# A change to a kernel

A Trainium2 kernel in raw Bass. Each change is traced through the code before it is run; then its result is given, and at the end why.

## The inputs

From the reference program:

~~~python
kernel_name = 'mk_gnn_resnorm_d1_gnn_r64_d28176'
_drawn_inputs = setup_inputs
def setup_inputs(seed: int=0):
    np.random.seed(seed)
    _w = jnp.asarray
    def _rec_inputs():
        import jax
        import jax.numpy as jnp
        _gk = jax.random.key(seed)
        x = -0.000202 + 1 * jax.random.normal(jax.random.fold_in(_gk, 1), (100000, 64), jnp.float32)
        src = jax.random.randint(jax.random.fold_in(_gk, 2), (50000,), 0, 100000, jnp.int32)
        dst = jnp.minimum((100000 * jax.random.uniform(jax.random.fold_in(_gk, 3), (50000,)) ** 2.0).astype(jnp.int32), 99999)
        _o = jnp.argsort(dst, stable=True)
        src = src[_o]
        dst = dst[_o]
        edge_attr_16 = -5.3897e-05 + 0.999841 * jax.random.normal(jax.random.fold_in(_gk, 12), (50000, 16), jnp.float32)
        return (x, src, dst, edge_attr_16)
    x, src, dst, edge_attr_16 = _rec_inputs()
    def _L0_gnn_setup():
        import jax, jax.numpy as jnp
        import numpy as np
        N_NODES = 100000
        N_EDGES = 25000
        D_IN = 64
        D_OUT = 64
        D_EDGE = 16
        NEG_SLOPE = 0.01
        LN_EPS = 1e-05
        key = jax.random.key(seed)
        ks = jax.random.split(key, 8)
        x = jax.random.normal(ks[0], (N_NODES, D_IN), dtype=jnp.float32)
        edge_attr = jax.random.normal(ks[1], (N_EDGES, D_EDGE), dtype=jnp.float32)
        W1 = jax.random.normal(ks[2], (D_OUT, D_IN + D_EDGE), dtype=jnp.float32) * 0.1
        W2 = jax.random.normal(ks[3], (D_OUT, D_IN), dtype=jnp.float32) * 0.1
        att_l = jax.random.normal(ks[4], (D_OUT,), dtype=jnp.float32) * 0.1
        att_r = jax.random.normal(ks[5], (D_IN,), dtype=jnp.float32) * 0.1
        bias = jnp.zeros((D_OUT,), dtype=jnp.float32)
        ln_gamma = jnp.ones((D_OUT,), dtype=jnp.float32)
        ln_beta = jnp.zeros((D_OUT,), dtype=jnp.float32)
        src = jax.random.randint(ks[6], (N_EDGES,), 0, N_NODES)
        dst = jax.random.randint(ks[7], (N_EDGES,), 0, N_NODES)
        return {'x': x, 'edge_attr': edge_attr, 'W1': W1, 'W2': W2, 'att_l': att_l, 'att_r': att_r, 'bias': bias, 'ln_gamma': ln_gamma, 'ln_beta': ln_beta, 'src': src, 'dst': dst}
    _L0_gnn_all = _L0_gnn_setup()
    _L0_gnn_in = {k: v for k, v in _L0_gnn_all.items() if k in ('W1', 'W2', 'att_l', 'att_r', 'bias', 'ln_gamma', 'ln_beta')}
    del _L0_gnn_all
    return {'x': x, 'src': src, 'dst': dst, 'edge_attr_16': edge_attr_16, 'L0_gnn_W1': _L0_gnn_in['W1'], 'L0_gnn_W2': _L0_gnn_in['W2'], 'L0_gnn_att_l': _L0_gnn_in['att_l'], 'L0_gnn_att_r': _L0_gnn_in['att_r'], 'L0_gnn_bias': _L0_gnn_in['bias'], 'L0_gnn_ln_gamma': _L0_gnn_in['ln_gamma'], 'L0_gnn_ln_beta': _L0_gnn_in['ln_beta']}
def setup_inputs(seed=0):
    import zlib
    import numpy as np
    out = dict(_drawn_inputs(seed))
    spreads = {'L0_gnn_bias': (0.0, 0.1), 'L0_gnn_ln_gamma': (1.0, 0.2), 'L0_gnn_ln_beta': (0.0, 0.1)}
    factors = {}
    for name, (base, spread) in spreads.items():
        noise = np.random.default_rng([zlib.crc32(name.encode()), seed]).standard_normal(out[name].shape)
        drawn = base * np.exp(spread * noise) if base else spread * noise
        out[name] = jnp.asarray(drawn.astype(out[name].dtype))
    for name, factor in factors.items():
        out[name] = (out[name] * factor).astype(out[name].dtype)
    return out
~~~

## The kernel

This version passes the check below. Parts that the changes do not touch are left out, as marked.

~~~python
import concourse.bass as bass
from concourse import mybir
from contextlib import ExitStack
def gnn_resnorm(nc, x, src, dst, edge_attr, W1, W2, att_l, att_r, bias, gamma, beta, out):
    f32, i32, i16 = mybir.dt.float32, mybir.dt.int32, mybir.dt.int16
    ALU, ACT, AX = mybir.AluOpType, mybir.ActivationFunctionType, mybir.AxisListType.X
    P = 128
    NODES, D = x.shape
    EDGES, DE = edge_attr.shape
    E1 = D + 1
    G = 2 * D + 1
    EPS, SLOPE = 1e-5, 0.01
    BIG = 1e30
    TINY = 1e-32
    FAR = 1 << 20
    EP, EW, BK, KB = 98, 512, 128, 4
    NB = EP * KB
    REST = EDGES - (EP - 1) * EW
    assert 0 < REST <= EW and EW == BK * KB
    EBITS = 9
    NW, NBITS = 782, 10
    assert P * NW >= NODES and NW < 1 << NBITS
    TN, TILES = 52, 15
    TW = TN * TILES
    EXTRA = NODES - P * TW
    XP = EXTRA // 4
    assert XP * 4 == EXTRA and XP <= P
    QN = TN // 4
    QUADS = TW // 4 + 1
    SIZES = (20, 32) + (TN,) * 13 + (28, 24)
    assert sum(SIZES) == TW
    TL = [(P, sum(SIZES[:i]), n) for i, n in enumerate(SIZES)]
    TL.append((XP, TW, 4))
    NT, AHEAD = len(TL), 3
    ROWS_V = {NT - 3: 16, NT - 2: 0}
    ROOTS = {i: [(max(TL[i][2] - 18, TL[i][2] // 2), i + 1)] for i in range(AHEAD, NT - 4)}
    ROOTS[NT - 4] = [(18, NT - 3), (40, NT - 2)]
    ROOTS[NT - 3] = [(0, NT - 1)]
    def windows_of(b, n):
        return sum(16 * (TL[i][2] // 4) for i in range(b, n, 3))
    XN, XTILES = 26, 14
    TX, TXTILES = 16, 26
    XC0 = XN * XTILES
    assert XC0 + TX * TXTILES == TW
    X_ENDS, X_PAIR, X_CAT, X_LAST, X_NODE = 8, 3, 4, 1, 10
    TXC = TX // 8
    NXC = TXC * TXTILES
    HALO = 3
    SB = BK + HALO
    HROWS = NB * SB + 4
    RING = 260
    ZONE = 204
    ROUNDS = [(k, b0, b1, lo) for k in range(KB - 1) for b0, b1, lo in ((0, 32, 0), (32, 64, 32), (64, 98, 64))]
    ROUNDS += [(KB - 1, b0, b1, lo) for b0, b1, lo in ((0, 32, 0), (32, 64, 32), (64, 82, 64), (82, 92, 64),
                                                       (92, 98, 64))]
    CHUNKS = []
    CHUNKS_OF = []
    for k, b0, b1, lo in ROUNDS:
        cuts = [b0, b1] if b1 - b0 <= 18 else [b0, (b0 + b1) // 2, b1]
        CHUNKS_OF.append(range(len(CHUNKS), len(CHUNKS) + len(cuts) - 1))
        CHUNKS += [(EP * k + a, EP * k + z) for a, z in zip(cuts, cuts[1:])]
    UNITS = [(k, b, min(b + 3, EP)) for k in range(KB) for b in range(0, EP, 3)]
    PERK = len(UNITS) // KB
    GROUPS = [(k, u, min(u + 2, PERK)) for k in range(KB) for u in range(0, PERK, 2)]
    NG = len(GROUPS)
    def unit_of(g):
        return (g // EP) * PERK + (g % EP) // 3
    def units_in(n):
        k, u0, u1 = GROUPS[n]
        return range(k * PERK + u0, k * PERK + u1)
    def blocks_in(n):
        us = [UNITS[u] for u in units_in(n)]
        return us[0][0], us[0][1], us[-1][2]
    SA = 78
    NJ, NZ = KB * SA, NB - KB * SA
    WAIT, JOIN, LATE = NG - 7, NG - 4, NG - 2
    assert blocks_in(JOIN - 1) == (KB - 1, SA - 6, SA) and NZ <= P
    ROUNDS_AT = {}
    for r, (k, b0, b1, lo) in enumerate(ROUNDS):
        n = min(n for n in range(NG) if blocks_in(n)[0] == k and blocks_in(n)[2] > b0)
        ROUNDS_AT.setdefault(n, []).append(r)
    assert sorted(ROUNDS_AT)[-3:] == [WAIT, JOIN, LATE] and all(ROUNDS[r][1] >= SA for r in ROUNDS_AT[JOIN])
    CH = 2000
    NCH = EDGES // CH
    assert NCH * CH == EDGES
    WORDS = 2 + DE
    SC_, SG, SN = 392, 28, 14
    SREST = EDGES - (P - 1) * SC_
    ranked = nc.dram_tensor("ranked_edges", (EDGES, WORDS), i32).ap()
    end_rows = nc.dram_tensor("end_rows", (EP * 3 * EW, 2), f32).ap()
    rank_pairs = nc.dram_tensor("rank_pairs", (HALO + EP * EW + 2 * EW, 2), f32).ap()
    node_slot = nc.dram_tensor("node_slot", (P * NW, 1), f32).ap()
    node_ar = nc.dram_tensor("node_ar", (P * NW, 1), f32).ap()
    ar_rows = nc.dram_tensor("ar_rows", (P * 4 * EW, 1), f32).ap()
    rank_ar = nc.dram_tensor("rank_ar", (EP * EW + 2 * EW, 1), f32).ap()
    slots = nc.dram_tensor("slot_rows", (HROWS, D), f32).ap()
    halo_rows = nc.dram_tensor("halo_rows", (NZ, HALO), i32).ap()
    attr_rows = nc.dram_tensor("attr_rows", (EP * EW, DE), f32).ap()
    ctx = ExitStack()
    with ctx:
        def sb(name, shape, dt=f32):
            return ctx.enter_context(nc.sbuf_tensor(name, shape, dt))
        def sem(name):
            return ctx.enter_context(nc.semaphore(name))
        def sems(name, n):
            return [sem(f"{name}{b}") for b in range(n)]
# ... lines 107 to 118 left out
        w65 = sb("w65", [E1, G])
# ... lines 120 to 125 left out
        sm = sb("sm", [P, 16])
# ... lines 127 to 133 left out
        ce = sb("ce", [P, 17, 514])
# ... lines 135 to 153 left out
        AW = EW // 2 * DE
        nu, nm0, nm1 = (home[:, b * NW:(b + 1) * NW] for b in range(3))
        nmask = [home[:, AW + b * (NW // 2):AW + (b + 1) * (NW // 2)].bitcast(i16) for b in range(NBITS)]
        NA = AW + NBITS * (NW // 2)
        nv = arn = home[:, NA:NA + NW]
        assert 3 * NW <= AW
        WR, WS = 5, 4
# ... lines 161 to 171 left out
        prod = sb("prod", [P, 18, D])
# ... lines 173 to 175 left out
        EMS, XPS = 69, 140
        em32 = [flat[0:EP, EMS * E1 + b * EW:EMS * E1 + (b + 1) * EW].bitcast(i32) for b in range(EBITS)]
        xp = [flat[:, XPS * E1 + b * TX * D:XPS * E1 + (b + 1) * TX * D] for b in range(3)]
        XT = XPS * E1 + 3 * TX * D
        xt2 = [flat[:, XT + b * 512:XT + (b + 1) * 512] for b in range(2)]
        assert EMS * E1 + EBITS * EW <= XPS * E1 and XT + 1024 <= ZONE * E1
        arx = sb("arx", [P, TW + 4])
        st = [sb(f"st{b}", [P, 2, 6]) for b in range(2)]
        nslot = sb("nslot", [P, QUADS * 4])
        qidx = sb("qidx", [P, QUADS], i32)
        qmask = sb("qmask", [P, 9 * QUADS], i16)
        BN = 3
        bn = [prod[:, :, :].rearrange("p n f -> p (n f)")[:, b * TN * 3:(b + 1) * TN * 3].rearrange(
            "p (q w) -> p q w", w=6) for b in range(BN)]
        def by_node(i, np_, nj):
            return bn[i % BN][0:np_, 0:nj // 2, :].rearrange("p q (h w) -> p (q h) w", h=2)
        FN = 4
        fin = [arx[:, b * 3 * TN:(b + 1) * 3 * TN].rearrange("p (k n) -> p k n", n=TN) for b in range(FN)]
        psA = ctx.enter_context(nc.psum_tensor("psA", [P, 2, 512], f32))
        psG = [ctx.enter_context(nc.psum_tensor(f"psG{b}", [P, 2, 512], f32)) for b in range(2)]
        psT = ctx.enter_context(nc.psum_tensor("psT", [P, 2, 512], f32))
        numbers_i = prod[:, :, :].rearrange("p n f -> p (n f)")[:, 0:784].bitcast(i32)
        wide, wider = ce[:, 13, 0:EP], ce[:, 14, 0:EW]
        chain = ce[0:E1, 0:4, 0:NB]
        tops, run = (ce[0:E1, k, 0:NB + 1] for k in (4, 5))
        tlast, joined = (ce[0:E1, k, 0:NB] for k in (6, 14))
        halo = arx[0:SA, 0:KB * HALO * D].rearrange("p (k h f) -> p k h f", h=HALO, f=D)
        fixed = prod[0:SA, KB * HALO:KB * HALO + KB, :]
        fixedz = prod[0:NZ, KB * HALO + KB, :]
        haloz = yard[0:NZ, 4620:4620 + HALO * D].rearrange("p (h f) -> p h f", f=D)
        fixsq = yard[0:NZ, 3840:3840 + KB * E1].rearrange("p (q f) -> p q f", f=E1)
        def spreadp(q, n):
            return psT[0:E1, q, 130:130 + n]
        def fixg(b):
            return psT[0:SA, b, 162:162 + 2 * G].rearrange("p (j w) -> p j w", w=G)
        fixgz = psT[0:NZ, 0, 0:G]
        by_two = qmask[:, 0:2 * QUADS].rearrange("p (q j) -> p q j", j=2)
        by_one = qmask[:, 2 * QUADS:5 * QUADS].rearrange("p (q j) -> p q j", j=3)
        none = qmask[:, 5 * QUADS:9 * QUADS]
        HT = 8
        def two_of(off, nq):
            return psT[:, 0, off // 2:off // 2 + 2 * nq].bitcast(i32).rearrange("p (q j) -> p q j", j=2)
        def one_of(off, nq):
            a = 3 * (off % (HT * TN)) // 4
            return psG[1][:, off // (HT * TN), a:a + 3 * nq].bitcast(i32).rearrange("p (q j) -> p q j", j=3)
        def pnone(off, nj):
            return psA[:, off // (9 * TN), off % (9 * TN):off % (9 * TN) + nj].bitcast(i32)
# ... lines 223 to 253 left out
        s_v = sem("s_v")
# ... lines 255 to 315 left out
        GS = 20
# ... lines 317 to 332 left out
        s_hw = sems("s_hw", 3)
# ... lines 334 to 337 left out
        s_fin = sem("s_fin")
        s_fmm = sem("s_fmm")
        s_fsq = sem("s_fsq")
        s_fdev = sem("s_fdev")
        s_fu = sem("s_fu")
# ... lines 343 to 358 left out
        def unsorted(eng):
            eng.wait_ge(s_flag, 1)
            return eng.If(eng.value_load(flagi[0:1, 0:1]) > 0)
        def over(row, n, width=D):
            return row.unsqueeze(1).broadcast_to([row.shape[0], n, width])
        def along(cols, width=D):
            return cols.unsqueeze(2).broadcast_to([cols.shape[0], cols.shape[1], width])
        def cut(n, size):
            return [slice(a, min(a + size, n)) for a in range(0, n, size)]
        def quarter(a):
            return a[:, 0:EW].rearrange("p (k e) -> p k e", e=BK)
        def ring(a, z):
            a0 = a % RING
            return xs[:, a0:a0 + z - a, :]
        def gview(n):
            k, b0, b1 = blocks_in(n)
            banks = (b1 - b0 + 2) // 3
            j = min(3, b1 - b0)
            return psG[n % 2][:, 0:banks, 0:3 * G].rearrange("p b (j w) -> p b j w", w=G)[:, :, 0:j, :], banks, j
        def tile_rows(t, i):
            if i == TILES:
                return t[P * TW:NODES, :].rearrange("(p n) f -> p n f", n=4)
            return t[0:P * TW, :].rearrange("(p n) f -> p n f", p=P)[:, i * TN:(i + 1) * TN, :]
        def node_rows(t, i):
            np_, off, nj = TL[i]
            if off == TW:
                return tile_rows(t, TILES)
            return t[0:P * TW, :].rearrange("(p n) f -> p n f", p=P)[:, off:off + nj, :]
        def part(t, i):
            return t[0:TL[i][0], 0:TL[i][2], :]
        def x_for_tensor(eng, t):
            c = XC0 + t * TX
            eng.dma_start(xp[t % 3], x[0:P * TW, :].rearrange("(p n) f -> p n f", p=P)[:, c:c + TX, :].rearrange(
                "p n f -> p (n f)")).then_inc(s_xp[t % 3], 16)
# ... lines 393 to 395 left out
        def _(sp):
            def edges(to, a, s):
                with nc.allow_non_contiguous_dma(reason="rows of the edge layout"):
                    sp.dma_start(to[0:EP - 2], a[0:(EP - 2) * EW].rearrange("(p c) ... -> p c ...", p=EP - 2)
                                 ).then_inc(s, 16)
                    sp.dma_start(to[EP - 2:EP - 1], a[(EP - 2) * EW:(EP - 1) * EW].rearrange(
                        "(p c) ... -> p c ...", p=1)).then_inc(s, 16)
                    sp.dma_start(to[EP - 1:EP, 0:REST], a[(EP - 1) * EW:EDGES].rearrange("(p c) ... -> p c ...", p=1)
                                 ).then_inc(s, 16)
            def neighbours(a, s):
                with nc.allow_non_contiguous_dma(reason="one number for each partition"):
                    sp.dma_start(dsti[1:EP - 1, 0:1], a[EW - 1:(EP - 2) * EW:EW, :]).then_inc(s, 16)
                    sp.dma_start(dsti[EP - 1:EP, 0:1], a[(EP - 1) * EW - 1:(EP - 1) * EW, :]).then_inc(s, 16)
                    sp.dma_start(dsti[0:EP - 2, EW + 1:EW + 2], a[EW:(EP - 2) * EW + 1:EW, :]).then_inc(s, 16)
                    sp.dma_start(dsti[EP - 2:EP - 1, EW + 1:EW + 2], a[(EP - 1) * EW:(EP - 1) * EW + 1, :]
                                 ).then_inc(s, 16)
# ... lines 412 to 425 left out
                def halves(to, a):
                    with nc.allow_non_contiguous_dma(reason="edges in rows of 392"):
                        sp.dma_start(to[0:P - 1], a[0:(P - 1) * SC_].rearrange("(p c) ... -> p c ...", p=P - 1)
                                     ).then_inc(s_fload, 16)
                        sp.dma_start(to[P - 1:P, 0:SREST], a[(P - 1) * SC_:EDGES].rearrange(
                            "(p c) ... -> p c ...", p=1)).then_inc(s_fload, 16)
# ... lines 432 to 435 left out
                def chunk(k):
                    sp.dma_start(rowi, dst[bass.ds(k * CH, CH)].unsqueeze(0).broadcast_to([P, CH])).then_inc(s_row, 16)
# ... lines 438 to 446 left out
            def early(b):
                sp.dma_start(xe[b % 3], x[0:P * TW, :].rearrange("(p n) f -> p n f", p=P)[:, b * XN:(b + 1) * XN, :]
                             ).then_inc(s_xe[b % 3], 16)
# ... lines 450 to 499 left out
            def x_rows(i):
                sp.dma_start(part(xt[i % 3], i), node_rows(x, i)).then_inc(s_x[i % 3], 16)
# ... lines 502 to 504 left out
            for n in range(NG):
                k, b0, b1 = blocks_in(n)
                _, banks, j = gview(n)
                sp.wait_ge(s_u, n + 1)
                sp.dma_start(slot_of[k, HALO:SB, b0:b1, :],
                             rowsu[n % 3][:, 0:banks, 0:j, :].rearrange("p b j f -> p (b j) f")
                             ).then_inc(s_hw[n % 3], 16)
                if n == 8:
                    sp.wait_ge(s_halo, 1)
                    sp.dma_start(halo_rows.rearrange("(p k) h -> p (k h)", k=KB),
                                 hidx[SA:EP, :, :].rearrange("p k h -> p (k h)")).then_inc(s_hz, 16)
                    sp.wait_ge(s_hz, 16)
                    with nc.allow_non_contiguous_dma(reason="three numbers for each partition"):
                        sp.dma_start(hidz[:, :], halo_rows[:, :]).then_inc(s_hz, 16)
                if n == JOIN - 1:
                    for b in range(3):
                        sp.wait_ge(s_hw[b], 16 * len(range(b, JOIN, 3)))
                    sp.wait_ge(s_fu, 1)
                    sp.dma_start(slots[0:NJ * SB, :].rearrange("(q p s) f -> s p q f", q=KB, s=SB)[HALO], fixed
                                 ).then_inc(s_fa, 16)
            for b in range(3):
                sp.wait_ge(s_hw[b], 16 * len(range(b, NG, 3)))
            sp.wait_ge(s_fu, 2)
            late = slots[NJ * SB:NB * SB, :].rearrange("(q s) f -> q s f", s=SB)
            sp.dma_start(late[:, HALO, :], fixedz).then_inc(s_fz, 16)
            sp.wait_ge(s_hg, 16 * KB * HALO)
            sp.dma_start(slots[0:NJ * SB, :].rearrange("(p k s) f -> p k s f", k=KB, s=SB)[:, :, 0:HALO, :], halo
                         ).then_inc(s_fw, 16)
            sp.wait_ge(s_hgz, 16 * HALO)
            sp.dma_start(late[:, 0:HALO, :], haloz).then_inc(s_fw, 16)
            for i in range(NT):
                if i + 3 < NT:
# ... lines 537 to 539 left out
                if i in ROWS_V:
                    sp.wait_ge(s_yv, sorted(ROWS_V).index(i) + 1)
                if i >= WS:
                    sp.wait_ge(s_st[i % WS], 16 * (i // WS))
                sp.dma_start(node_rows(out, i), part(wt[i % WR], i)).then_inc(s_st[i % WS], 16)
            for b in range(WS):
                sp.wait_ge(s_st[b], 16 * len(range(b, NT, WS)))
        @block.gpsimd
        def _(pool):
# ... lines 549 to 584 left out
            def window(to, table, numbers, s):
                gp.indirect_dma_start(to, None, table, bass.IndirectOffsetOnAxis(ap=numbers, axis=0)).then_inc(s, 16)
            def end_windows():
                pool.wait_ge(s_zero, 16 * 12)
                pool.wait_ge(s_ridx, 1)
                pool.wait_ge(s_prow, 16)
                window(pairwin[0:EP, :], end_rows[:, :], smi[0:EP, 3:4], s_pwin)
            def rank_rows():
                pool.wait_ge(s_flat, 16)
                pool.wait_ge(s_rowx, 1)
                window(rowwin, rank_pairs[:, :], smi[:, 8:9], s_rwin)
            def node_windows():
                pool.wait_ge(s_nidx, 1)
                window(nodewin, rank_pairs[:, :], smi[:, 9:10], s_nwin)
            def halo_windows():
                for k in range(KB):
                    window(hwin[:, k, :, :].rearrange("p h w -> p (h w)"), rank_pairs[:, :], smi[0:EP, 4 + k:5 + k], s_hwin)
            def ar_windows():
                pool.wait_ge(s_arrow, 16)
                window(arwin, ar_rows[:, :], smi[:, 10:11], s_awin)
            def edge_windows():
                pool.wait_ge(s_rar, 16)
                window(er0[:, 0:EW + 1], rank_ar[:, :], smi[0:EP, 0:1], s_ewin)
            AT = {31: end_windows, 46: rank_rows, 54: node_windows, 62: halo_windows, 121: ar_windows, 135: edge_windows}
            assert max(AT) < ZONE
            pool.wait_ge(s_srcb, 1)
            for c, (a, z) in enumerate(CHUNKS):
                for g in range(a, z):
# ... lines 613 to 619 left out
                    if g == ZONE:
                        pool.wait_ge(s_er, 1)
                    if g >= RING and (g == RING or unit_of(g - RING) != unit_of(g - RING - 1)):
                        pool.wait_ge(s_mm1, unit_of(g - RING) + 1)
                    gp.indirect_dma_start(xs[:, g % RING, 0:D], None, x[:, :], bass.IndirectOffsetOnAxis(
                        ap=srcb[:, g:g + 1], axis=0)).then_inc(s_gs[c % GS], 16)
            for b in range(3):
                pool.wait_ge(s_hw[b], 16 * len(range(b, JOIN, 3)))
            pool.wait_ge(s_fa, 16)
            pool.wait_ge(s_halo, 1)
            for k in range(KB):
                for h in range(HALO):
                    window(halo[:, k, h, :], slots[0:NJ * SB, :], hidx[0:SA, k, h:h + 1], s_hg)
            for b in range(3):
                pool.wait_ge(s_hw[b], 16 * len(range(b, NG, 3)))
            pool.wait_ge(s_fz, 16)
            pool.wait_ge(s_hz, 32)
            for h in range(HALO):
                window(haloz[:, h, :], slots[:, :], hidz[:, h:h + 1], s_hgz)
            pool.wait_ge(s_fw, 32)
# ... lines 640 to 653 left out
        def _(act):
            A = nc.scalar
            def deviation(out_, total_, bias_):
                return A.activation(out_, total_, ACT.Sqrt, scale=1.0 / D, bias=bias_)
            tiny_bias = sc[:, 6:7]
# ... lines 659 to 666 left out
            def transposed(n):
                for k in range(next_xc[0], next_xc[0] + n):
                    act.wait_ge(s_xtp, k + 1)
                    if k >= 2:
                        act.wait_ge(s_xm, k - 1)
                    A.copy(xt2[k % 2], psA[:, k % 2, :]).then_inc(s_xt, 1)
                    if k % TXC == TXC - 1 and k // TXC + 3 < TXTILES:
                        x_for_tensor(act, k // TXC + 3)
                next_xc[0] += n
# ... lines 676 to 687 left out
            act.wait_ge(s_bv, 1)
            deviation(sc[:, 1:2], sc[:, 1:2], eps[:, :]).then_inc(s_bd, 1)
            transposed(X_CAT)
            act.wait_ge(s_cat, 1)
# ... lines 692 to 728 left out
            def weights(r):
                k, b0, b1, lo = ROUNDS[r]
                act.wait_ge(s_z, r + 1)
                if r:
                    act.wait_ge(s_wtr, r)
                A.activation(quarter(m0)[lo:b1, k, :], quarter(v_)[lo:b1, k, :], ACT.Exp).then_inc(s_ex, 1)
            def run_exps(n, c0, c1):
                act.wait_ge(s_cx, n)
                A.activation(chain[:, 0:4, c0:c1], chain[:, 0:4, c0:c1], ACT.Exp).then_inc(s_cm, 1)
            def out_of_blocks(u):
                k, b0, b1 = UNITS[u]
                act.wait_ge(s_mm1, u + 1)
                if u >= 3:
                    act.wait_ge(s_mm2, u - 2)
                A.copy(agg[u % 3][:, 0:(b1 - b0) * BK], psA[0:E1, u % 2, 0:(b1 - b0) * BK]).then_inc(s_agg, 1)
                act.wait_ge(s_agg, u + 1)
                A.copy(ends[0:E1, :, :].rearrange("p t (b k) -> p k b t", k=KB)[:, k, b0:b1, :],
                       agg[u % 3][:, 0:(b1 - b0) * BK].rearrange("p (b s) -> p b s", s=BK)[:, :, 0:BK:BK - 1]
                       ).then_inc(s_ft, 1)
            def squares(n):
                g, banks, j = gview(n)
                act.wait_ge(s_mm2, units_in(n)[-1] + 1)
                if n >= 2:
                    act.wait_ge(s_g, n - 1)
                for b in range(banks):
                    for i in range(j):
                        ins = A.activation(sqr[n % 2][:, b, i, :], g[:, b, i, D:G], ACT.Square,
                                           accum_out=st[n % 2][:, 0, b * j + i:b * j + i + 1])
                ins.then_inc(s_sq, 1)
            def roots(n):
                w = gview(n)[1] * gview(n)[2]
                act.wait_ge(s_sq, n + 1)
                deviation(st[n % 2][:, 0, 0:w], st[n % 2][:, 0, 0:w], tiny_bias).then_inc(s_dev, 1)
            for n in range(NG + 2):
                if n == JOIN:
                    run_exps(1, 0, NJ)
                for r in ROUNDS_AT.get(n, ()):
                    weights(r)
                if n < NG:
                    for u in units_in(n):
                        out_of_blocks(u)
                if 0 <= n - 1 < NG:
                    squares(n - 1)
                    roots(n - 1)
                if n == JOIN + 1:
                    act.wait_ge(s_fmm, 1)
                    for q in range(KB):
                        ins = A.activation(fixsq[0:SA, q, :], fixg(q // 2)[:, q % 2, D:G], ACT.Square,
                                           accum_out=sm[0:SA, 4 + q:5 + q])
                    ins.then_inc(s_fsq, 1)
                    act.wait_ge(s_fsq, 1)
                    deviation(sm[0:SA, 4:8], sm[0:SA, 4:8], tiny_bias[0:SA, :]).then_inc(s_fdev, 1)
            run_exps(2, NJ, NB)
            act.wait_ge(s_fmm, 2)
            A.activation(fixsq[0:NZ, 0, :], fixgz[:, D:G], ACT.Square, accum_out=sm[0:NZ, 12:13]).then_inc(s_fsq, 1)
            act.wait_ge(s_fsq, 2)
            deviation(sm[0:NZ, 12:13], sm[0:NZ, 12:13], tiny_bias[0:NZ, :]).then_inc(s_fdev, 1)
            act.wait_ge(s_quad, 1)
            act.wait_ge(s_fu, 2)
            A.copy(psT[:, 0, 0:2 * QUADS].bitcast(i32), qmask[:, 0:2 * QUADS])
            for b, (q0, q1) in enumerate(((0, HT * QN), (HT * QN, QUADS))):
                A.copy(psG[1][:, b, 0:3 * (q1 - q0)].bitcast(i32), qmask[:, 2 * QUADS + 3 * q0:2 * QUADS + 3 * q1])
            A.copy(psA[:, 0, 0:9 * TN].bitcast(i32), none[:, 0:9 * TN])
            A.copy(psA[:, 1, 0:6 * TN + 4].bitcast(i32), none[:, 9 * TN:4 * QUADS]).then_inc(s_qm, 1)
            def root(i):
                np_, off, nj = TL[i]
                act.wait_ge(s_bn, i + 1)
                deviation(fin[i % FN][0:np_, 0, 0:nj], by_node(i, np_, nj)[:, :, 2], eps[0:np_, :]).then_inc(s_sd, 1)
            def apply(i, j0, j1):
                np_, off, nj = TL[i]
                act.wait_ge(s_rb, i + 1)
                for j in range(j0, j1):
                    ins = A.activation(wt[i % WR][0:np_, j, :], wt[i % WR][0:np_, j, :], ACT.Identity,
                                       bias=fin[i % FN][0:np_, 2, j:j + 1], scale=fin[i % FN][0:np_, 1, j:j + 1])
                if j1 == ROWS_V.get(i, nj):
                    ins.then_inc(s_y, 1)
# ... lines 805 to 818 left out
        def _(pe):
            T = nc.tensor
            pe.wait_ge(s_const, 2)
            pe.wait_ge(s_bad, 1)
            T.matmul(psT[:, 0, 0:1], ones[0:EP, :], flag[0:EP, :], start=True, stop=True).then_inc(s_badp, 1)
            pe.wait_ge(s_srcf, 1)
            for k in range(KB):
                ins = T.transpose(psT[:, 1, k * EP:(k + 1) * EP], t1[:, k * BK:(k + 1) * BK], ident[0:EP, 0:EP])
            ins.then_inc(s_srct, 1)
            pe.wait_ge(s_cum, 1)
            T.matmul(psT[0:EP, 0, 1:2], tri[:, :], cum[:, EW - 1:EW], start=True, stop=True).then_inc(s_rps, 1)
            pe.wait_ge(s_lr, 1)
            pe.wait_ge(s_srcb, 1)
# ... lines 832 to 835 left out
            def node_products(k):
                pe.wait_ge(s_xt, k + 1)
                for j in range(4):
                    c = k * 8 + 2 * j
                    ins = T.matmul(psG[0][:, 1, c:c + 2], xt2[k % 2][:, j * P:(j + 1) * P], att2[:, :], start=True, stop=True)
                ins.then_inc(s_xm, 1)
# ... lines 842 to 859 left out
            T.matmul(psG[0][:, 0, 0:D + DE], alrep[:, :], w1[:, :], start=True, stop=True)
            T.matmul(psG[0][0:D, 0, BK:BK + D], w2[:, :], centre[:, :], start=True, stop=True).then_inc(s_wps, 1)
            transposes(X_CAT)
            pe.wait_ge(s_pwin, 16)
# ... lines 864 to 871 left out
            pe.wait_ge(s_last, 1)
            T.matmul(psT[:, 0, 0:EP], ones[0:EP, :], diag[:, 0, 0:EP], start=True, stop=True).then_inc(s_lastp, 1)
            transposes(X_NODE - X_LAST)
            pe.wait_ge(s_w65, 1)
# ... lines 876 to 887 left out
            def scores(r):
                k, b0, b1, lo = ROUNDS[r]
                pe.wait_ge(s_el, r + 1)
                T.transpose(psT[0:b1, 0, 0:BK], elb[:, k * EP:k * EP + b1], ident[:, :]).then_inc(s_elt, 1)
                pe.wait_ge(s_ex, r + 1)
                if r:
                    pe.wait_ge(s_wb, r)
                T.transpose(psT[:, 1, 0:b1 - lo], quarter(m0)[lo:b1, k, :], ident[lo:b1, lo:b1]).then_inc(s_wtr, 1)
            def sums(u):
                k, b0, b1 = UNITS[u]
                pe.wait_ge(s_l, u + 1)
                if u >= 2:
                    pe.wait_ge(s_agg, u - 1)
                for j in range(b1 - b0):
                    ins = T.matmul(psA[0:E1, u % 2, j * BK:(j + 1) * BK], xs[:, (k * EP + b0 + j) % RING, :],
                                   hotw[u % 4][:, j, :], start=True, stop=True)
                ins.then_inc(s_mm1, 1)
            def through_weights(n):
                if n >= 2:
                    pe.wait_ge(s_g, n - 1)
                for i, u in enumerate(units_in(n)):
                    k, b0, b1 = UNITS[u]
                    pe.wait_ge(s_agg, u + 1)
                    for j in range(b1 - b0):
                        ins = T.matmul(psG[n % 2][:, i, j * G:(j + 1) * G], agg[u % 3][:, j * BK:(j + 1) * BK],
                                       w65[:, :], start=True, stop=True)
                    ins.then_inc(s_mm2, 1)
            def to_all(n, rows_, c0, c1):
                pe.wait_ge(s_cd, n)
                for q in range(2):
                    ins = T.matmul(spreadp(q, c1 - c0), ones[0:rows_, 0:E1], diag[0:rows_, q, c0:c1], start=True, stop=True)
                ins.then_inc(s_cp, 1)
            for n in range(NG + 1):
                if n == JOIN:
                    to_all(1, SA, 0, NJ)
                if n == LATE:
                    pe.wait_ge(s_fsq, 1)
                for r in ROUNDS_AT.get(n, ()):
                    scores(r)
                if n < NG:
                    for u in units_in(n):
                        sums(u)
                if n == LATE + 1:
                    to_all(2, EP, NJ, NB)
                if n:
                    through_weights(n - 1)
                if n == JOIN + 1:
                    pe.wait_ge(s_fin, 1)
                    for q in range(KB):
                        ins = T.matmul(fixg(q // 2)[:, q % 2, :], joined[:, q * SA:(q + 1) * SA], w65[:, :],
                                       start=True, stop=True)
                    ins.then_inc(s_fmm, 1)
            pe.wait_ge(s_fin, 2)
            T.matmul(fixgz, joined[:, NJ:NB], w65[:, :], start=True, stop=True).then_inc(s_fmm, 1)
        @block.vector
        def _(dve):
            V = nc.vector
            count = [0]
            def step(ins):
                ins.then_inc(s_v, 1)
                count[0] += 1
                dve.wait_ge(s_v, count[0])
            def done(ins, s, value):
                ins.then_inc(s, 1)
                dve.wait_ge(s, value)
# ... lines 953 to 970 left out
                def then(ins):
                    dve.drain()
# ... lines 973 to 1062 left out
            step(V.tensor_copy(w65[0:D, D:2 * D], psG[0][0:D, 0, BK:BK + D]))
            V.tensor_tensor(w65[:, 0:D], w65[:, D:2 * D], grow[0:E1, :], ALU.mult).then_inc(s_w65, 1)
            def feature_terms(h, parts):
                for c in parts:
                    a = attr[h][:, c, :]
                    step(V.tensor_tensor(a, a, over(vrow[0:EP, D:D + DE], c.stop - c.start, DE), ALU.mult))
                    V.tensor_reduce(ze[:, h * (EW // 2) + c.start:h * (EW // 2) + c.stop], a, AX, ALU.add)
            terms = cut(EW // 2, 32)
            next_x = [0]
            def node_scores(n):
                for b in range(next_x[0], next_x[0] + n):
                    dve.wait_ge(s_xe[b % 3], 16 * (b // 3 + 1))
                    for c in cut(XN, 7):
                        ins = V.tensor_tensor(xe[b % 3][:, c, :], xe[b % 3][:, c, :], over(arow, c.stop - c.start),
                                              ALU.mult)
                    step(ins)
                    V.tensor_reduce(arx[:, b * XN:(b + 1) * XN], xe[b % 3], AX, ALU.add).then_inc(s_xeu, 1)
                next_x[0] += n
# ... lines 1081 to 1087 left out
            next_c, prod_read = [0], [0]
            def source_scores(n, prod=prod):
                for c in range(next_c[0], next_c[0] + n):
                    a, z = CHUNKS[c]
# ... lines 1092 to 1096 left out
                    step(ins)
                    V.tensor_reduce(elb[:, a:z], prod[:, 0:z - a, :], AX, ALU.add).then_inc(s_v, 1)
                    count[0] += 1
                    prod_read[0] = count[0]
# ... lines 1101 to 1123 left out
            def spread(q, cols):
                return V.tensor_tensor(diag[:, q, :].rearrange("p (k b) -> p k b", b=EP), over(ident[0:EP, 0:EP], KB, EP),
                                       along(cols, EP), ALU.mult)
# ... lines 1127 to 1168 left out
            dve.wait_ge(s_hwin, 16 * KB)
            V.tensor_scalar(hidx[:, :, :], hwin[:, :, :, 1], -1.0, float(HALO), ALU.add, ALU.max).then_inc(s_halo, 1)
            dve.wait_ge(s_pp, 1)
            for q in range(2):
# ... lines 1173 to 1189 left out
            def scores(r):
                k, b0, b1, lo = ROUNDS[r]
                if next_c[0] <= CHUNKS_OF[r][-1]:
                    source_scores(CHUNKS_OF[r][-1] + 1 - next_c[0])
                dve.wait_ge(s_v, prod_read[0])
                V.tensor_copy(blk[:, 29:30], blk[:, 28:29]).then_inc(s_el, 1)
                z, f, m = (quarter(a)[lo:b1, k, :] for a in (v_, t1, u_))
                q = slice(k * BK, (k + 1) * BK)
                q1 = slice(k * BK + 1, (k + 1) * BK + 1)
                dve.wait_ge(s_elt, r + 1)
                step(V.tensor_tensor(z, psT[lo:b1, 0, 0:BK], quarter(ze)[lo:b1, k, :], ALU.add))
                step(V.scalar_tensor_tensor(z, z, SLOPE, z, ALU.mult, ALU.max))
                step(V.tensor_tensor_scan(f, pf[lo:b1, q], z, -BIG, ALU.add, ALU.max))
                step(V.tensor_tensor_scan(m[:, ::-1], pf[lo:b1, q1][:, ::-1], f[:, ::-1], -BIG, ALU.add, ALU.max))
                V.tensor_tensor(z, z, m, ALU.subtract).then_inc(s_z, 1)
            def weights(r):
                k, b0, b1, lo = ROUNDS[r]
                dve.wait_ge(s_wtr, r + 1)
                done(V.tensor_copy(wb[:, k * EP + b0:k * EP + b1], psT[:, 1, b0 - lo:b1 - lo]), s_wb, r + 1)
            def places(u):
                k, b0, b1 = UNITS[u]
                if u >= 4:
                    dve.wait_ge(s_mm1, u - 3)
                for j in range(b1 - b0):
                    g = k * EP + b0 + j
                    ins = V.tensor_scalar(hotw[u % 4][:, j, :], iota[:, 0:BK], lrb[:, g:g + 1], wb[:, g:g + 1],
                                          ALU.is_equal, ALU.mult)
                ins.then_inc(s_l, 1)
            def norms(n):
                g, banks, j = gview(n)
                w = banks * j
                rs = st[n % 2][:, 1, 0:w]
                dve.wait_ge(s_dev, n + 1)
                step(V.reciprocal(rs, st[n % 2][:, 0, 0:w]))
                if n >= 3:
                    dve.wait_ge(s_hw[n % 3], 16 * (n // 3))
                u = rowsu[n % 3][:, 0:banks, 0:j, :]
                by_block = rs.rearrange("p (b j) -> p b j", j=j).unsqueeze(3).broadcast_to([P, banks, j, D])
                done(V.tensor_tensor(u, g[:, :, :, 0:D], by_block, ALU.mult), s_g, n + 1)
                flat_u = rowsu[n % 3].rearrange("p b j f -> p (b j) f")[:, 0:w, :]
                V.tensor_tensor(flat_u, flat_u, over(erow, w), ALU.add).then_inc(s_u, 1)
            def run_spread(rows_, b0, b1, c0):
                w = b1 - b0
                for q, cols in enumerate((u_[0:rows_, 0:EW:BK], u_[0:rows_, BK - 1:EW:BK])):
                    ins = V.tensor_tensor(diag[0:rows_, q, c0:c0 + KB * w].rearrange("p (k b) -> p k b", b=w),
                                          over(ident[0:rows_, b0:b1], KB, w), along(cols, w), ALU.mult)
                ins.then_inc(s_cd, 1)
            def three(a):
                return a.rearrange("p (b k) -> p b k", k=KB)
            def run_factors(n, c0, c1):
                def in_order(q):
                    return spreadp(q, c1 - c0).rearrange("p (k b) -> p b k", k=KB)
                dve.wait_ge(s_cp, n)
                c, d = slice(c0, c1), slice(c0 + 1, c1 + 1)
                if n == 1:
                    V.memset(tops[:, 0:1], -BIG)
                    V.memset(run[:, 0:1], 0.0)
                step(V.tensor_copy(three(tlast[:, c]), in_order(1)))
                step(V.tensor_tensor_scan(tops[:, d], pens[:, 0, c], tlast[:, c], -BIG if n == 1 else tops[:, c0:c0 + 1],
                                          ALU.add, ALU.max))
                V.tensor_tensor(chain[:, 0, c], tops[:, c], pens[:, 0, c], ALU.add)
                V.tensor_tensor(chain[:, 1, c], tlast[:, c], tops[:, d], ALU.subtract)
                step(V.tensor_tensor(chain[:, 3, c], tops[:, c], pens[:, 1, c], ALU.add))
                V.tensor_tensor(chain[:, 0, c], chain[:, 0, c], tops[:, d], ALU.subtract)
                step(V.tensor_tensor(three(joined[:, c]), in_order(0), three(chain[:, 3, c]), ALU.max))
                V.tensor_tensor(three(chain[:, 2, c]), in_order(0), three(joined[:, c]), ALU.subtract)
                V.tensor_tensor(chain[:, 3, c], chain[:, 3, c], joined[:, c], ALU.subtract).then_inc(s_cx, 1)
            def run_ends(n, c0, c1):
                c, d = slice(c0, c1), slice(c0 + 1, c1 + 1)
                dve.wait_ge(s_cm, n)
                step(V.tensor_tensor(tlast[:, c], ends[0:E1, 1, c], chain[:, 1, c], ALU.mult))
                V.tensor_tensor(chain[:, 2, c], ends[0:E1, 0, c], chain[:, 2, c], ALU.mult)
                step(V.tensor_tensor_scan(run[:, d], chain[:, 0, c], tlast[:, c], 0.0 if n == 1 else run[:, c0:c0 + 1],
                                          ALU.mult, ALU.add))
                step(V.tensor_tensor(chain[:, 3, c], chain[:, 3, c], run[:, c], ALU.mult))
                V.tensor_tensor(joined[:, c], chain[:, 2, c], chain[:, 3, c], ALU.add).then_inc(s_fin, 1)
            def run_rows():
                dve.wait_ge(s_fdev, 1)
                step(V.reciprocal(sm[0:SA, 8:12], sm[0:SA, 4:8]))
                for b in range(2):
                    ins = V.tensor_tensor(fixed[:, 2 * b:2 * b + 2, :], fixg(b)[:, :, 0:D],
                                          along(sm[0:SA, 8 + 2 * b:10 + 2 * b]), ALU.mult)
                step(ins)
                V.tensor_tensor(fixed, fixed, over(erow[0:SA, :], KB), ALU.add).then_inc(s_fu, 1)
            def windows_and_masks():
                dve.wait_ge(s_nsr, 32)
                has = ce[:, 11:13, :].rearrange("p a b -> p (a b)")[:, 0:QUADS * 4]
                by4 = has.rearrange("p (q j) -> p q j", j=4)
                top, num, o2, o3 = (ce[:, k, 0:QUADS] for k in (13, 8, 2, 3))
                V.tensor_scalar(none, nslot[:, :], 0.0, None, ALU.is_equal)
                V.tensor_reduce(top, nslot[:, :].rearrange("p (q j) -> p q j", j=4), AX, ALU.max)
                step(V.tensor_scalar(has, nslot[:, :], 0.0, None, ALU.is_gt))
                V.tensor_tensor(o2, by4[:, :, 0], by4[:, :, 1], ALU.add)
                step(V.tensor_reduce(num, by4, AX, ALU.add))
                V.tensor_tensor(qidx[:, :], top, num, ALU.subtract)
                step(V.tensor_tensor(o3, o2, by4[:, :, 2], ALU.add))
                V.tensor_tensor(by_one[:, :, 2], by4[:, :, 1], by4[:, :, 0], ALU.is_gt)
                V.scalar_tensor_tensor(by_one[:, :, 1], o2, 1.0, by4[:, :, 2], ALU.is_equal, ALU.mult)
                V.scalar_tensor_tensor(by_two[:, :, 1], o3, 1.0, by4[:, :, 3], ALU.is_equal, ALU.mult)
                V.tensor_tensor(top, by4[:, :, 2], by4[:, :, 3], ALU.max)
                step(V.scalar_tensor_tensor(num, o3, 1.0, by4[:, :, 3], ALU.not_equal, ALU.mult))
                V.scalar_tensor_tensor(by_two[:, :, 0], o2, 0.0, top, ALU.is_equal, ALU.mult)
                V.scalar_tensor_tensor(by_one[:, :, 0], o3, 3.0, num, ALU.is_lt, ALU.mult).then_inc(s_quad, 1)
                dve.wait_ge(s_bd, 1)
                step(V.reciprocal(sc[:, 2:3], sc[:, 1:2]))
                step(V.tensor_scalar(crow[:, :], brow, sc[:, 2:3], None, ALU.mult))
                step(V.tensor_tensor(crow[:, :], crow[:, :], grow, ALU.mult))
                step(V.tensor_tensor(crow[:, :], crow[:, :], erow, ALU.add))
            for n in range(NG + 3):
                rounds = ROUNDS_AT.get(n, ())
                if n == WAIT:
                    windows_and_masks()
                if n == JOIN:
                    run_factors(1, 0, NJ)
                if n == LATE:
                    norms(n - 3)
                    run_rows()
                for r in rounds:
                    scores(r)
                    if r == rounds[0] and 0 <= n - 3 < NG and n != LATE:
                        norms(n - 3)
                    weights(r)
                if n < NG:
                    for u in units_in(n):
                        places(u)
                if not rounds and 0 <= n - 3 < NG:
                    norms(n - 3)
                if n == LATE + 1:
                    run_spread(EP, SA, EP, NJ)
                if n == JOIN - 1:
                    run_spread(SA, 0, SA, 0)
                if n == JOIN + 1:
                    run_ends(1, 0, NJ)
                if n == LATE + 1:
                    run_factors(2, NJ, NB)
            run_ends(2, NJ, NB)
            dve.wait_ge(s_fdev, 2)
            step(V.reciprocal(sm[0:NZ, 13:14], sm[0:NZ, 12:13]))
            V.scalar_tensor_tensor(fixedz, fixgz[:, 0:D], sm[0:NZ, 13:14], erow[0:NZ, :], ALU.mult, ALU.add).then_inc(s_fu, 1)
            def selected(i):
                np_, off, nj = TL[i]
# ... lines 1331 to 1347 left out
            def moments(i):
                np_, off, nj = TL[i]
                y = wt[i % WR][0:np_, 0:nj, :]
                for q in range(nj // 2):
                    ins = V.bn_stats(bn[i % BN][0:np_, q, :], y[:, 2 * q:2 * q + 2, :].rearrange("p n f -> p f n"))
                ins.then_inc(s_bn, 1)
            def factors(i):
                np_, off, nj = TL[i]
                f = fin[i % FN][0:np_, :, 0:nj]
                dve.wait_ge(s_sd, i + 1)
                step(V.reciprocal(f[:, 1, :], f[:, 0, :]))
                V.scalar_tensor_tensor(f[:, 2, :], by_node(i, np_, nj)[:, :, 1], -1.0, f[:, 1, :], ALU.mult, ALU.mult
                                       ).then_inc(s_rb, 1)
            def scaled(i):
                np_, off, nj = TL[i]
                for j in range(ROWS_V[i], nj):
                    ins = V.tensor_scalar(wt[i % WR][0:np_, j, :], wt[i % WR][0:np_, j, :],
                                          fin[i % FN][0:np_, 1, j:j + 1], fin[i % FN][0:np_, 2, j:j + 1],
                                          ALU.mult, ALU.add)
                ins.then_inc(s_yv, 1)
# ... lines 1368 to 1376 left out
def kernel(**inputs):
# ... lines 1378 to 1383 left out
    for name in ("x", "src", "dst", "edge_attr_16", "L0_gnn_W1", "L0_gnn_W2", "L0_gnn_att_l", "L0_gnn_att_r",
# ... lines 1385 to 1387 left out
        args.append(nc.dram_tensor(f"in_{name}_dram", a.shape, _mybir.dt.from_np(a.dtype), kind="ExternalInput").ap())
    args.append(nc.dram_tensor("out_0_dram", (100000, 64), _mybir.dt.float32, kind="ExternalOutput").ap())
# ... lines 1390 to 1393 left out
~~~

## The check

Each version is built for the chip and then run in the instruction-level simulator with its race detector on. The run must end, and the outputs must be finite and agree with the reference within bounds. A version can fail by a data race, a semaphore race, a deadlock, NaN or inf, wrong values, a read of memory that it has not written, or a refusal by the build. The simulator fills memory that was never written with NaN and refuses most reads of bytes that still belong to an earlier tile.

## Change 1, to the kernel above

~~~diff
--- before.py
+++ after.py
@@ -51,7 +51,7 @@
     RING = 260
     ZONE = 204
     ROUNDS = [(k, b0, b1, lo) for k in range(KB - 1) for b0, b1, lo in ((0, 32, 0), (32, 64, 32), (64, 98, 64))]
-    ROUNDS += [(KB - 1, b0, b1, lo) for b0, b1, lo in ((0, 32, 0), (32, 64, 32), (64, 82, 64), (82, 92, 64),
+    ROUNDS += [(KB - 1, b0, b1, lo) for b0, b1, lo in ((0, 32, 0), (32, 64, 32), (64, 66, 64), (66, 82, 64), (82, 92, 64),
                                                        (92, 98, 64))]
     CHUNKS = []
     CHUNKS_OF = []
@@ -71,15 +71,15 @@
     def blocks_in(n):
         us = [UNITS[u] for u in units_in(n)]
         return us[0][0], us[0][1], us[-1][2]
-    SA = 78
+    SA = 66
     NJ, NZ = KB * SA, NB - KB * SA
-    WAIT, JOIN, LATE = NG - 7, NG - 4, NG - 2
-    assert blocks_in(JOIN - 1) == (KB - 1, SA - 6, SA) and NZ <= P
+    WAIT, LATE = NG - 6, NG - 2
+    assert blocks_in(WAIT - 1) == (KB - 1, SA - 6, SA) and NZ <= P
     ROUNDS_AT = {}
     for r, (k, b0, b1, lo) in enumerate(ROUNDS):
         n = min(n for n in range(NG) if blocks_in(n)[0] == k and blocks_in(n)[2] > b0)
         ROUNDS_AT.setdefault(n, []).append(r)
-    assert sorted(ROUNDS_AT)[-3:] == [WAIT, JOIN, LATE] and all(ROUNDS[r][1] >= SA for r in ROUNDS_AT[JOIN])
+    assert sorted(ROUNDS_AT)[-3:] == [WAIT, NG - 4, LATE] and all(ROUNDS[r][1] == SA for r in ROUNDS_AT[WAIT])
     CH = 2000
     NCH = EDGES // CH
     assert NCH * CH == EDGES
@@ -516,9 +516,9 @@
                     sp.wait_ge(s_hz, 16)
                     with nc.allow_non_contiguous_dma(reason="three numbers for each partition"):
                         sp.dma_start(hidz[:, :], halo_rows[:, :]).then_inc(s_hz, 16)
-                if n == JOIN - 1:
+                if n == WAIT - 1:
                     for b in range(3):
-                        sp.wait_ge(s_hw[b], 16 * len(range(b, JOIN, 3)))
+                        sp.wait_ge(s_hw[b], 16 * len(range(b, WAIT, 3)))
                     sp.wait_ge(s_fu, 1)
                     sp.dma_start(slots[0:NJ * SB, :].rearrange("(q p s) f -> s p q f", q=KB, s=SB)[HALO], fixed
                                  ).then_inc(s_fa, 16)
@@ -624,7 +624,7 @@
                     gp.indirect_dma_start(xs[:, g % RING, 0:D], None, x[:, :], bass.IndirectOffsetOnAxis(
                         ap=srcb[:, g:g + 1], axis=0)).then_inc(s_gs[c % GS], 16)
             for b in range(3):
-                pool.wait_ge(s_hw[b], 16 * len(range(b, JOIN, 3)))
+                pool.wait_ge(s_hw[b], 16 * len(range(b, WAIT, 3)))
             pool.wait_ge(s_fa, 16)
             pool.wait_ge(s_halo, 1)
             for k in range(KB):
@@ -760,8 +760,15 @@
                 act.wait_ge(s_sq, n + 1)
                 deviation(st[n % 2][:, 0, 0:w], st[n % 2][:, 0, 0:w], tiny_bias).then_inc(s_dev, 1)
             for n in range(NG + 2):
-                if n == JOIN:
+                if n == WAIT:
                     run_exps(1, 0, NJ)
+                    act.wait_ge(s_fmm, 1)
+                    for q in range(KB):
+                        ins = A.activation(fixsq[0:SA, q, :], fixg(q // 2)[:, q % 2, D:G], ACT.Square,
+                                           accum_out=sm[0:SA, 4 + q:5 + q])
+                    ins.then_inc(s_fsq, 1)
+                    act.wait_ge(s_fsq, 1)
+                    deviation(sm[0:SA, 4:8], sm[0:SA, 4:8], tiny_bias[0:SA, :]).then_inc(s_fdev, 1)
                 for r in ROUNDS_AT.get(n, ()):
                     weights(r)
                 if n < NG:
@@ -770,14 +777,6 @@
                 if 0 <= n - 1 < NG:
                     squares(n - 1)
                     roots(n - 1)
-                if n == JOIN + 1:
-                    act.wait_ge(s_fmm, 1)
-                    for q in range(KB):
-                        ins = A.activation(fixsq[0:SA, q, :], fixg(q // 2)[:, q % 2, D:G], ACT.Square,
-                                           accum_out=sm[0:SA, 4 + q:5 + q])
-                    ins.then_inc(s_fsq, 1)
-                    act.wait_ge(s_fsq, 1)
-                    deviation(sm[0:SA, 4:8], sm[0:SA, 4:8], tiny_bias[0:SA, :]).then_inc(s_fdev, 1)
             run_exps(2, NJ, NB)
             act.wait_ge(s_fmm, 2)
             A.activation(fixsq[0:NZ, 0, :], fixgz[:, D:G], ACT.Square, accum_out=sm[0:NZ, 12:13]).then_inc(s_fsq, 1)
@@ -918,10 +917,14 @@
                     ins = T.matmul(spreadp(q, c1 - c0), ones[0:rows_, 0:E1], diag[0:rows_, q, c0:c1], start=True, stop=True)
                 ins.then_inc(s_cp, 1)
             for n in range(NG + 1):
-                if n == JOIN:
+                if n == WAIT - 3:
                     to_all(1, SA, 0, NJ)
-                if n == LATE:
-                    pe.wait_ge(s_fsq, 1)
+                if n == WAIT:
+                    pe.wait_ge(s_fin, 1)
+                    for q in range(KB):
+                        ins = T.matmul(fixg(q // 2)[:, q % 2, :], joined[:, q * SA:(q + 1) * SA], w65[:, :],
+                                       start=True, stop=True)
+                    ins.then_inc(s_fmm, 1)
                 for r in ROUNDS_AT.get(n, ()):
                     scores(r)
                 if n < NG:
@@ -931,12 +934,6 @@
                     to_all(2, EP, NJ, NB)
                 if n:
                     through_weights(n - 1)
-                if n == JOIN + 1:
-                    pe.wait_ge(s_fin, 1)
-                    for q in range(KB):
-                        ins = T.matmul(fixg(q // 2)[:, q % 2, :], joined[:, q * SA:(q + 1) * SA], w65[:, :],
-                                       start=True, stop=True)
-                    ins.then_inc(s_fmm, 1)
             pe.wait_ge(s_fin, 2)
             T.matmul(fixgz, joined[:, NJ:NB], w65[:, :], start=True, stop=True).then_inc(s_fmm, 1)
         @block.vector
@@ -1275,7 +1272,7 @@
                 dve.wait_ge(s_nsr, 32)
                 has = ce[:, 11:13, :].rearrange("p a b -> p (a b)")[:, 0:QUADS * 4]
                 by4 = has.rearrange("p (q j) -> p q j", j=4)
-                top, num, o2, o3 = (ce[:, k, 0:QUADS] for k in (13, 8, 2, 3))
+                top, num, o2, o3 = (ce[:, k, 0:QUADS] for k in (13, 8, 9, 10))
                 V.tensor_scalar(none, nslot[:, :], 0.0, None, ALU.is_equal)
                 V.tensor_reduce(top, nslot[:, :].rearrange("p (q j) -> p q j", j=4), AX, ALU.max)
                 step(V.tensor_scalar(has, nslot[:, :], 0.0, None, ALU.is_gt))
@@ -1298,15 +1295,13 @@
             for n in range(NG + 3):
                 rounds = ROUNDS_AT.get(n, ())
                 if n == WAIT:
+                    run_factors(1, 0, NJ)
                     windows_and_masks()
-                if n == JOIN:
-                    run_factors(1, 0, NJ)
-                if n == LATE:
-                    norms(n - 3)
+                    run_ends(1, 0, NJ)
                     run_rows()
                 for r in rounds:
                     scores(r)
-                    if r == rounds[0] and 0 <= n - 3 < NG and n != LATE:
+                    if r == rounds[0] and 0 <= n - 3 < NG:
                         norms(n - 3)
                     weights(r)
                 if n < NG:
@@ -1316,10 +1311,8 @@
                     norms(n - 3)
                 if n == LATE + 1:
                     run_spread(EP, SA, EP, NJ)
-                if n == JOIN - 1:
+                if n == WAIT - 4:
                     run_spread(SA, 0, SA, 0)
-                if n == JOIN + 1:
-                    run_ends(1, 0, NJ)
                 if n == LATE + 1:
                     run_factors(2, NJ, NB)
             run_ends(2, NJ, NB)
~~~

### Trace

Step 1. The diff, hunk by hunk.
- `ROUNDS`: the last quarter's (64, 82) becomes (64, 66) and (66, 82). This touches `CHUNKS`, `ROUNDS_AT`, and the counts of `s_el`, `s_elt`, `s_ex`, `s_z`, `s_wtr`, `s_wb`.
- `SA` 78 to 66, `WAIT` to NG - 6, `JOIN` gone, asserts changed. This touches `NJ`, `NZ`, `halo`, `fixed`, `fixg`, `fixsq`, `haloz`.
- SP: the store of `fixed` moves to n == WAIT - 1. Pool: its `s_hw` wait count follows WAIT.
- ACT: the squares and deviation of `fixg` move from JOIN + 1 to WAIT, behind `run_exps(1)`.
- PE: `to_all(1)` moves to WAIT - 3, the `fixg` matmuls to WAIT, and `pe.wait_ge(s_fsq, 1)` at LATE goes.
- DVE: `o2, o3` move to `ce` rows 9 and 10. `run_factors(1)`, `run_ends(1)`, `run_rows()` all run at WAIT, and `run_spread(SA, 0, SA, 0)` at WAIT - 4. The special `norms` order at LATE goes.

Step 2. Numbers and asserts. One quarter has 33 units and 17 groups, so NG = 68, WAIT = 62, LATE = 66. In the last quarter group 51 + i covers blocks 6i to 6i + 6, and group 61 covers 60 to 66. `blocks_in(WAIT - 1) == (KB - 1, SA - 6, SA)` holds with 60 and 66. NJ = 264 and NZ = 392 - 264 = 128, so `NZ <= P` holds exactly. Rounds starting at 0, 32, 64, 66, 82, 92 fall at n = 51, 56, 61, 62, 64, 66. The last three are [62, 64, 66], and the round at 62 has b0 = 66 = SA. Both asserts hold.

Step 3. Widths in PSUM. `spreadp` spans columns 130 to 394 for 264 columns, and `fixg` spans 162 to 420. Both stay inside 512. `fixgz` uses 128 partitions by 129 columns. `haloz` and `fixsq` use at most 128 partitions. The `halo_rows` store from `hidx[SA:EP]` is 32 rows of 4, or 128 rows. The shapes close.

Step 4. Can the moved waits deadlock? DVE ends n = 58 with `s_cd` 1, PE at 59 meets it and raises `s_cp` 1. At 62 DVE raises `s_cx` 1, ACT's `run_exps(1, 0, NJ)` raises `s_cm` 1, DVE raises `s_fin` 1, PE raises `s_fmm` 1, and ACT raises `s_fdev` 1, which `run_rows` awaits. ACT reaches n = 62 after `squares(60)`, which needs `s_mm2` from PE's `through_weights(60)` at n = 61 and `s_g` 59 from `norms(58)` at DVE n = 61. Nothing in this chain waits on DVE work after WAIT. No cycle appears.

Step 5. Does the removed `pe.wait_ge(s_fsq, 1)` leave `fixg` exposed to later transposes or to a bank collision? The next psT write is PE's `scores` at n = 62, behind `pe.wait_ge(s_el, r + 1)`. That increment is issued by DVE after `run_rows`, which waited for `s_fdev` and stepped its own `fixg` reads. ACT and DVE are both finished with those banks, so the order closes there. `to_all(1)` at 59 follows `s_cd`, which DVE raises after the wb copy of the round at 56 was waited for by `done`. At 61 the transposes use columns 0 to 127 and leave 130 to 394 alone. DVE then waits for `s_wtr` before it reads `spreadp` at 62.

Step 6. Does the moved `run_spread` read what it needs? At n = 58 it reads `u_[0:rows_, 0:EW:BK]` and `u_[0:rows_, BK - 1:EW:BK]` with rows_ = 66, all four quarters. `u_` is written by `scores`: `z, f, m = (quarter(a)[lo:b1, k, :] for a in (v_, t1, u_))`. By n = 58 the last quarter has had only rounds (0, 32) and (32, 64). Rows 64 and 65 of quarter 3 are written at n = 61, three groups later. In the passing code the spread ran at 63, after the round at 61.
So the maxima of blocks 64·4 + 3 = 259 and 263 are taken from whatever `u_` held. Their earlier content comes from lines left out. If those bytes were never written, the simulator refuses the read. If they are stale finite scratch, the rescaling is wrong where a destination crosses the edges of those blocks. Where none crosses, the penalties and the later normalisation mostly hide it. This is a real fault, but its visible form depends on unseen lines.

Step 7. Scratch in `ce`. `windows_and_masks` now runs after `run_factors(1)`, whose live results are in rows 0 to 6 and 14. Rows 8, 9, 10, 11, 12 and 13 do not meet those. Where `pens` and `ends` live is left out, so rows 9 and 10 stay open without a claim.

Step 8. Does `fixed` survive until its store? `fixed = prod[0:SA, KB * HALO:KB * HALO + KB, :]` is prod rows 12 to 15. `run_rows` fills it at DVE n = 62. The very next call is `scores(r)` for round (66, 82), which calls `source_scores` when `next_c[0] <= CHUNKS_OF[r][-1]`. That chunk has z - a = 16 and is reduced from `prod[:, 0:z - a, :]`, rows 0 to 15. Is it perhaps computed beforehand? Its blocks are g = 360 to 375, above RING = 260, so the gathers wait on `s_mm1` from sums that need this loop's `places`. The printed loop calls `source_scores` only from `scores`, so it runs here. Some lines of its body are left out, but the reduce must read products freshly placed in those 16 rows. Rows 12 to 15 are overwritten.

Step 9. Could the store have read them earlier? SP at n = 61 first does `sp.wait_ge(s_u, n + 1)`, that is 62. `s_u` reaches 62 in `norms(61)`, which DVE issues at n = 64. The `fixed` store comes after that, so it always follows the overwrite at n = 62. This is ordered through DVE and `s_u`, so it is not a race. At 64 the chunk is 10 wide and at 66 it is 6 wide, neither reaching row 12, so the store itself runs beside no conflicting write. In the passing code `fixed` was filled at LATE, with only the 6-wide chunk behind it.

Step 10. What arrives in the output? Slot HALO of each of the first 264 blocks receives x times the attention row instead of the normalised first-run value plus `erow`. These are finite. Nodes that take that slot, directly or through a halo window, get wrong residuals, and LayerNorm keeps the error of order one. Hundreds of rows are affected.

Step 11. Weighing. The clobbered `fixed` is certain on every schedule and gives finite wrong values without a race. The early spread is also certain as an order fault, and could show as NaN or an unwritten read if `u_` had never been used in quarter 3, rows 64 and 65; full-width scratch use makes stale finite data likelier. Deadlock and PSUM conflicts closed. The forecast is wrong values.

Verdict before the run: it gives wrong values (chance of passing: 4 in 100).

### Result

The version failed with a data race.

~~~text
RaceCondition: Single-core race (core 0)
WRITE(prod) without proper synchronization with prior op WRITE(prod) which is DVE instruction #1044, but this WRITE is only synchronized with DVE instructions through #1043.
Prior Instruction I-8732 : DVE TensorTensor wait:S[s_v]>=328 out=[dt.float32@prod_set+768:[[1152, 66], [1, 256]]] in=[dt.float32@prod_set+768:[[1152, 66], [1, 256]], dt.float32@rows_set+192:[[256, 66], [0, 4], [1, 64]]] op=AluOpType.add  update:S[s_fu]++1
Current Instruction I-8736 : DVE TensorTensor out=[dt.float32@prod_set+512:[[1152, 128], [1, 512]]] in=[dt.float32@xs_set+7020:[[16900, 128], [65, 8], [1, 64]], dt.float32@vrow_set:[[80, 128], [0, 8], [1, 64]]] op=AluOpType.mult  update:S[s_v]++1
~~~

## Trying a fix

Step 8 found this: I-8732 is `run_rows` writing `fixed` from prod+768, row 12; I-8736, chunk blocks 368 to 375, rewrites rows 8 to 15, synchronised only through #1043, against Step 9. `source_scores` must precede `run_rows`. Step 6's early spread and its `to_all` move too.

~~~diff
--- before.py
+++ after.py
@@ -918,5 +918,5 @@
                 ins.then_inc(s_cp, 1)
             for n in range(NG + 1):
-                if n == WAIT - 3:
+                if n == WAIT:
                     to_all(1, SA, 0, NJ)
                 if n == WAIT:
@@ -1299,4 +1299,5 @@
                     windows_and_masks()
                     run_ends(1, 0, NJ)
+                    source_scores(CHUNKS_OF[rounds[0]][-1] + 1 - next_c[0])
                     run_rows()
                 for r in rounds:
@@ -1312,5 +1313,5 @@
                 if n == LATE + 1:
                     run_spread(EP, SA, EP, NJ)
-                if n == WAIT - 4:
+                if n == WAIT - 1:
                     run_spread(SA, 0, SA, 0)
                 if n == LATE + 1:
~~~

The 16-wide chunk is consumed before `fixed` is filled, and the first step of `run_rows` waits past its reduce. Later chunks are 10 and 6 wide. The gathers need only units long finished. The spread follows the scores of rows 64 and 65, and PE meets `s_cd` at 62 without a cycle. The main risk is that `o2, o3` in `ce` rows 9 and 10 may meet `pens` or `ends`, whose homes are left out. Chance of passing: 72 in 100.

The patched version passed the check.

The run confirms that the overwrite of `fixed` and its race are gone; the patched version was not run on a chip. It cures the fault: the 16-row products are consumed before `fixed` is filled. It gives up the early spread and `to_all`, and puts one chunk's scores ahead of `run_rows`. No run tested those two moves alone, so the fault of Step 6 is not proven by them. Parts of the gather loop and of `source_scores` are left out, so that the earlier call waits for nothing later rests on the passing run and not on the printed lines alone. The words "against Step 9" go too far: the message names another pair than the one that Step 9 ordered.

## Why change 1 failed

The deciding rule is the message's: two overlapping writes on the Vector engine need a wait or an explicit drain to order them. The add raises `s_fu`, for which the Vector engine does not wait. Before the change `run_rows` ran at LATE, where only a chunk of six rows followed, so no later product reached `fixed`.

A semaphore between the two writes would only have silenced the race detector, because the store waits for `s_u` 62, after the overwrite. A chip would be harmed too: even with both writes in queue order, the store sends products to `slots`. The code settles that.

The trace in hindsight. Step 8 found the exact overwrite. Step 9 then closed the race question with "This is ordered through DVE and `s_u`, so it is not a race". That sentence holds for the store and the overwrite, the pair that Step 9 ordered. It never asked what orders the add before the product write. The printed code showed it: the add carries `s_fu`, not `step`, and no printed Vector wait names `s_fu`. Step 11 repeated the error with "finite wrong values without a race". The wrong values follow from the code, but the run stopped at the race before showing any.

Step 6 recounts correctly: the spread at n = 58 reads rows 64 and 65 of quarter 3, which `scores` writes at n = 61. The failing run did not object to it before it stopped. On whether it "could show as NaN": the Vector engine ran that spread before the race, and the run reported neither NaN nor an unwritten read.

Step 7 left rows 9 and 10 open. The patched version keeps `o2` and `o3` there and passes, so the forecast's main risk did not come about.

To carry over. When a result is moved earlier into shared scratch, check the next writer of those bytes on the same engine as well as the later reader: on the Vector engine the two writes need an explicit drain or a wait between them, whether the engine waits for the first write itself, for a later compute instruction of its own, or for another engine that has waited for it. The bytes must also survive until the store.
